# Two-layer graph network: adjacency aggregation, then masked eight-head attention with residuals

A Trainium2 kernel in Tile, and a series of changes to it. Each change is traced through the code, then its result is given.

The kernel takes 64 graphs in groups of two, so `NG` is 32. The first loop runs layer 0: normalisation, aggregation by the adjacency and a projection, with the residual and the hidden state left in DRAM. The second loop loads them back and runs projections, masked scores, exponentials, `attend` and the output projection. TensorE multiplies, with Winograd-style products that trade one product for sums, many of them on GpSimd; VectorE and ScalarE empty the eight PSUM banks, which `bank` and `give` hand out by number. The code fixes the order of issue itself with `after` and `tick` under `tc.manual_schedule()`, while Tile supplies slots and semaphores. Sums of the softmax denominators and their reciprocals go to `stats`, and one beyond `BOUND` sends the whole job to `general_path`.

## The inputs

The reference program's inputs, by name, type and shape:

~~~text
x: float32 [64, 256, 512]
adj: float32 [256, 256]
L0_gnn_weight: float32 [512, 512]
L0_gnn_bias: float32 [512]
L1_gnn_Wq: float32 [512, 512]
L1_gnn_bq: float32 [512]
L1_gnn_Wk: float32 [512, 512]
L1_gnn_bk: float32 [512]
L1_gnn_Wv: float32 [512, 512]
L1_gnn_bv: float32 [512]
L1_gnn_Wo: float32 [512, 512]
L1_gnn_bo: float32 [512]
~~~

## The kernel

This version passes the check below. Parts that the changes do not touch are left out, as marked.

~~~python
from contextlib import ExitStack
import concourse.bass as bass
import concourse.tile as tile
from concourse import mybir
from concourse.masks import make_identity
from concourse._compat import with_exitstack
F32 = mybir.dt.float32
I32 = mybir.dt.int32
AF = mybir.ActivationFunctionType
ALU = mybir.AluOpType
AX = mybir.AxisListType
P = 128
EPS = 1e-5
SCALE = 1.0 / 8.0
MASKED = -1000000000.0
BOUND = 1.0e15
def load_weight(nc, pool, w, name):
    t = pool.tile([P, w.shape[0] // P, w.shape[1]], F32, name=name)
    nc.sync.dma_start(t, w.rearrange("(c p) o -> p c o", p=P))
    return t
def load_row(queue, pool, b, name):
    t = pool.tile([P, b.shape[0]], F32, name=name)
    queue.dma_start(t, bass.AP(tensor=b.tensor, offset=b.offset, ap=[[0, P], [1, b.shape[0]]]))
    return t
def load_column(nc, pool, b, name):
    t = pool.tile([P, b.shape[0] // P], F32, name=name)
    nc.sync.dma_start(t, b.rearrange("(c p) -> p c", p=P))
    return t
def moments(nc, pool, mv, t, src, name):
    st = pool.tile([P, nc.vector.BN_STATS_DIM], F32, tag="st", name=f"st_{name}_{t}")
    nc.vector.bn_stats(st, src)
    nc.vector.bn_aggr(mv[:, t, :], st)
def norm_scales(nc, pool, mhalf, mv, name):
    n = mv.shape[1]
    rs = pool.tile([P, n], F32, tag="rs", name=f"rs_{name}")
    nb = pool.tile([P, n], F32, tag="nb", name=f"nb_{name}")
    nc.gpsimd.tensor_scalar(rs, mv[:, :, 1], EPS, None, op0=ALU.add)
    nc.gpsimd.tensor_tensor(rs, rs, mhalf[:, :n], op=ALU.pow)
    nc.gpsimd.tensor_scalar(nb, mv[:, :, 0], -1.0, None, op0=ALU.mult)
    nc.gpsimd.tensor_tensor(nb, nb, rs, op=ALU.mult)
    return rs, nb
def general_path(tc, x, adj, w0, b0, wq, bq, wk, bk, wv, bv, wo, bo, out):
    nc = tc.nc
    B, N, D = x.shape
    H, HD = 8, D // 8
    DC, NT, HP = D // P, N // P, H // 2
    with ExitStack() as ctx:
        const = ctx.enter_context(tc.tile_pool(name="g_const", bufs=1))
        act = ctx.enter_context(tc.tile_pool(name="g_act", bufs=1))
        att = ctx.enter_context(tc.tile_pool(name="g_att", bufs=2))
        small = ctx.enter_context(tc.tile_pool(name="g_small", bufs=2))
        psum = ctx.enter_context(tc.tile_pool(name="g_psum", bufs=1, space=bass.MemoryType.PSUM))
        adj_sb = const.tile([P, NT, N], F32, name="g_adj")
# ... lines 54 to 64 left out
        ident = const.tile([P, P], F32, name="g_ident")
        make_identity(nc, ident)
        mhalf = const.tile([P, NT], F32, name="g_mhalf")
        nc.vector.memset(mhalf, -0.5)
        adjT = const.tile([P, NT, N], F32, name="g_adjT")
        pa = psum.tile([P, NT, N], F32, tag="mm", name="g_pa", bufs=2)
# ... lines 71 to 74 left out
        mask = const.tile([P, NT, N], F32, name="g_mask")
        nc.vector.tensor_scalar(mask, adj_sb, -1.0, 1.0, op0=ALU.mult, op1=ALU.add)
        nc.vector.tensor_scalar(mask, mask, MASKED, None, op0=ALU.mult)
        mask_b = mask.rearrange("p t m -> p (t m)")[:, None, :].to_broadcast([P, 2, NT * N])
        def body(i):
            xt = act.tile([P, NT, D], F32, name="g_xt")
            nc.sync.dma_start(xt, x[bass.ds(i, 1)].rearrange("b (t p) d -> p (b t) d", p=P))
            mv = small.tile([P, NT, 2], F32, name="g_mv0")
# ... lines 83 to 85 left out
            h = act.tile([P, NT, D], F32, name="g_h")
            for t in range(NT):
                nc.scalar.activation(h[:, t, :], xt[:, t, :], AF.Relu, bias=nb[:, t:t + 1], scale=rs[:, t:t + 1])
            nc.gpsimd.tensor_tensor(xt, xt, b0_r[:, None, :].to_broadcast([P, NT, D]), op=ALU.add)
            yT = act.tile([P, DC, N], F32, name="g_yT")
            for d in range(DC):
                ps = psum.tile([P, N], F32, tag="mm", name=f"g_py{d}", bufs=2)
# ... lines 93 to 96 left out
            x1 = act.tile([P, NT, D], F32, name="g_x1")
            mv = small.tile([P, NT, 2], F32, name="g_mv1")
            for t in range(NT):
                ps = psum.tile([P, D], F32, tag="mm", name=f"g_pw{t}", bufs=2)
# ... lines 101 to 106 left out
            h1T = act.tile([P, DC, N], F32, name="g_h1T")
            for t in range(NT):
                h1 = act.tile([P, D], F32, name="g_h1")
                nc.scalar.activation(h1, x1[:, t, :], AF.Relu, bias=nb[:, t:t + 1], scale=rs[:, t:t + 1])
                ps = psum.tile([P, DC, P], F32, tag="mm", name=f"g_ph{t}", bufs=2)
                for d in range(DC):
                    nc.tensor.transpose(ps[:, d, :], h1[:, d * P:(d + 1) * P], ident)
                nc.vector.tensor_copy(h1T[:, :, t * P:(t + 1) * P], ps)
            nc.gpsimd.tensor_tensor(x1, x1, bo_r[:, None, :].to_broadcast([P, NT, D]), op=ALU.add)
            qk = []
            for w, bias, n in ((wq_sb, bq_c, "q"), (wk_sb, bk_c, "k")):
                o = act.tile([P, HP, N], F32, name=f"g_{n}T")
                for m in range(HP):
                    ps = psum.tile([P, N], F32, tag="mm", name=f"g_p{n}{m}", bufs=2)
# ... lines 121 to 125 left out
            v = act.tile([P, NT, D], F32, name="g_v")
            for t in range(NT):
                ps = psum.tile([P, D], F32, tag="mm", name=f"g_pv{t}", bufs=2)
# ... lines 129 to 132 left out
            oT = act.tile([P, HP, N], F32, name="g_oT")
            for hp in range(HP):
                ps = psum.tile([P, 2, NT * N], F32, tag="sc", name=f"g_sc{hp}")
                for t in range(NT):
                    for j in range(2):
                        nc.tensor.matmul(ps[:, j, t * N:(t + 1) * N],
                                         qk[0][j * HD:(j + 1) * HD, hp, t * P:(t + 1) * P],
                                         qk[1][j * HD:(j + 1) * HD, hp, :], start=True, stop=True)
                a = att.tile([P, 2 * NT, N], F32, tag="a", name=f"g_a{hp}")
                nc.vector.scalar_tensor_tensor(a.rearrange("p (j t) m -> p j (t m)", j=2), ps, SCALE, mask_b,
                                               op0=ALU.mult, op1=ALU.add)
                nmax = small.tile([P, 2 * NT], F32, name="g_nmax")
                nc.vector.tensor_reduce(nmax, a, AX.X, ALU.max, negate=True)
                den = small.tile([P, 2 * NT], F32, name="g_den")
                for i4 in range(2 * NT):
                    nc.scalar.activation(a[:, i4, :], a[:, i4, :], AF.Exp, bias=nmax[:, i4:i4 + 1],
                                         accum_out=den[:, i4:i4 + 1])
                rden = small.tile([P, 2 * NT], F32, name="g_rden")
                nc.vector.reciprocal(rden, den)
                for i4 in range(2 * NT):
                    nc.gpsimd.tensor_scalar(a[:, i4, :], a[:, i4, :], rden[:, i4:i4 + 1], None, op0=ALU.mult)
                po = psum.tile([P, N], F32, tag="po", name=f"g_po{hp}")
                aT = att.tile([P, 2, NT, N], F32, tag="aT", name=f"g_aT{hp}")
                for j in range(2):
                    ps = psum.tile([P, NT, N], F32, tag="mm", name=f"g_tr{hp}{j}", bufs=2)
# ... lines 158 to 162 left out
                    for k in range(NT):
                        nc.tensor.matmul(po[j * HD:(j + 1) * HD, :], v[:, k, (2 * hp + j) * HD:(2 * hp + j + 1) * HD],
                                         aT[:, j, k, :], start=(k == 0), stop=(k == NT - 1))
                nc.vector.tensor_copy(oT[:, hp, :], po)
            for t in range(NT):
                ps = psum.tile([P, D], F32, tag="mm", name=f"g_pp{t}", bufs=2)
# ... lines 169 to 192 left out
):
    nc = tc.nc
    B, N, D = x.shape
    H, HD = 8, D // 8
    DC = D // P
    NT = N // P
    GB = 2
    T = GB * NT
    GN = GB * N
    NG = B // GB
    HQ = 2
    HF = D // 2
    assert (N, D, HD, GN) == (256, 512, 64, 512)
    nc.scalar.preload_act_table_set("natural_log_exp_and_others")
    keep = ctx.enter_context(tc.tile_pool(name="keep", bufs=1))
    stats = keep.tile([P, 2, NG * HQ], F32, name="stats")
    flag = keep.tile([1, 1], I32, name="flag")
    main = ExitStack()
    const = main.enter_context(tc.tile_pool(name="const", bufs=1))
    dram = main.enter_context(tc.tile_pool(name="between", bufs=1, space=bass.MemoryType.DRAM))
    xpool = main.enter_context(tc.tile_pool(name="x", bufs=4))
    act = main.enter_context(tc.tile_pool(name="act", bufs=1))
    tmp = main.enter_context(tc.tile_pool(name="tmp", bufs=3))
    small = main.enter_context(tc.tile_pool(name="small", bufs=4))
    psum = main.enter_context(tc.tile_pool(name="psum", bufs=1, space=bass.MemoryType.PSUM))
    main.enter_context(tc.manual_schedule())
    free_banks, bank_of, whole = list(range(8)), {}, [False] * 8
    def bank(shape, name, seed=None, times=1.0, partial=False):
        i = next((i for i in free_banks if whole[i] != partial), None if seed is not None else free_banks[0])
        free_banks.remove(i)
        t = psum.tile(shape, F32, tag=f"bank{i}", name=name)
        bank_of[id(t)] = (i, t)
        if seed is not None:
            nc.scalar.mul(t, seed, times)
        return t
    def give(t, all_written=True):
        i = bank_of.pop(id(t))[0]
        free_banks.append(i)
        whole[i] = all_written
    clock, later, entered = [0], [], [0]
    def after(delay, fn, *args):
        entered[0] += 1
        later.append((clock[0] + delay, entered[0], fn, args))
    def tick():
        clock[0] += 1
        due = sorted((e for e in later if e[0] <= clock[0]), key=lambda e: e[:2])
        later[:] = [e for e in later if e[0] > clock[0]]
        for _, _, fn, args in due:
            fn(*args)
    X, H0, Q, K, V, OT = {}, {}, {}, {}, {}, {}
    NI = P // 32
    def by_block(dram_k, i):
        return dram_k.rearrange("(i t b) d -> i b t d", i=NI, t=NT)[i]
    def blocks_of(xt, i, k):
        return xt[32 * i:32 * i + 32, k * NT:(k + 1) * NT, :]
    def load(g):
        X[g] = xpool.tile([P, T, D], F32, tag="x", name=f"x_{g}")
        for k in range(GB):
            for i in range(NI):
                nc.sync.dma_start(blocks_of(X[g], i, k), by_block(x[g * GB + k], i))
    def quarter(xt, i, k):
        return xt[:, k * NT:(k + 1) * NT, i * HF:(i + 1) * HF]
    X1 = [dram.tile([GB, N, D], F32, name=f"residual_{g}") for g in range(NG)]
    HT = [dram.tile([P, DC, NI, GB, N // NI], F32, name=f"hidden_{g}") for g in range(NG)]
    load(0)
    adj_r = tmp.tile([P, NT, N], F32, tag="u", name="adj_r")
# ... lines 259 to 262 left out
    ident = const.tile([P, P], F32, name="ident")
    make_identity(nc, ident)
    mhalf = const.tile([P, T], F32, name="mhalf")
    nc.vector.memset(mhalf, -0.5)
    ones = const.tile([P, HD], F32, name="ones")
    nc.vector.memset(ones, 1.0)
    adjT = const.tile([P, NT, N], F32, name="adjT")
    def turn_adjacency():
        adj_p = tmp.tile([P, NT, N], F32, tag="u", name="adj_p")
# ... lines 272 to 281 left out
    maskT = const.tile([P, NT, N], F32, name="maskT")
    maskT_f = maskT.rearrange("p k n -> p (k n)")
    top = const.tile([P, N], F32, name="top")
    top_b = top[:, None, :].to_broadcast([P, 2 * NT, N])
    def masks():
        adj_sb = tmp.tile([P, NT, N], F32, tag="u", name="adj_sb")
# ... lines 288 to 290 left out
        for k in range(NT):
            for t in range(NT):
                nc.tensor.transpose(pm[:, k, t * P:(t + 1) * P], adj_sb[:, t, k * P:(k + 1) * P], ident)
        nc.vector.tensor_scalar(maskT, pm, -1.0, 1.0, op0=ALU.mult, op1=ALU.add)
        give(pm, False)
        yield
        nc.vector.tensor_scalar(maskT, maskT, MASKED, None, op0=ALU.mult)
        yield
        nc.vector.tensor_scalar(adj_sb, adj_sb, -1.0, 1.0, op0=ALU.mult, op1=ALU.add)
        yield
        nc.vector.tensor_scalar(adj_sb, adj_sb, MASKED, None, op0=ALU.mult)
        yield
        rowmax = small.tile([P, NT], F32, tag="rowmax", name="rowmax", bufs=1)
        nc.vector.tensor_reduce(rowmax, adj_sb, AX.X, ALU.max)
        spread = tmp.tile([P, NT, P], F32, tag="u", name="spread")
        nc.vector.tensor_copy(spread, rowmax[:, :, None].to_broadcast([P, NT, P]))
# ... lines 307 to 313 left out
    def load_layer1(n):
# ... lines 315 to 319 left out
        else:
            bv_c = const.tile([P, DC], F32, name="bv_c")
            wo_sb = const.tile([P, DC, D], F32, name="wo_sb")
# ... lines 323 to 329 left out
    def out_bias():
        wo_sb, bo_r, bv_c = L1["o"]
        bvb = tmp.tile([P, DC, P], F32, tag="u", name="bvb")
        nc.vector.tensor_copy(bvb, bv_c[:, :, None].to_broadcast([P, DC, P]))
        yield
        ps = bank([P, D], "pbo")
        for d in range(DC):
            nc.tensor.matmul(ps, bvb[:, d, :], wo_sb[:, d, :], start=(d == 0), stop=(d == DC - 1))
        nc.vector.tensor_tensor(bo_r, ps, bo_r, op=ALU.add)
        give(ps)
        split_bias(bo_r)
    W = {}
    def weight_sums(eng, w, n, spread=None):
        def part(i, j):
            return w[:, 2 * j:2 * j + 2, i * HF:(i + 1) * HF]
        s = {m: const.tile([P, 2, HF], F32, name=f"w{n}_{m}") for m in ("s1", "s2", "s4")}
        ops = ((s["s1"], part(1, 0), part(1, 1), ALU.add), (s["s2"], s["s1"], part(0, 0), ALU.subtract),
               (part(1, 0), part(0, 0), part(1, 0), ALU.subtract), (s["s4"], part(0, 1), s["s2"], ALU.subtract))
        for i, (o, p, q, op) in enumerate(ops):
            todo = lambda o=o, p=p, q=q, op=op: eng.tensor_tensor(o, p, q, op=op)
            if spread is None:
                todo()
            else:
                after(spread[i], todo)
        W[n] = dict(s, a11=part(0, 0), a12=part(0, 1), a22=part(1, 1), s3=part(1, 0))
    class Halves:
        def __init__(self, name, tokens, which):
            self.tokens = tokens
            self.t = {n: act.tile([P, 2, N], F32, tag=f"{n}{which}", name=f"{n}_{name}")
                      for n in ("t1", "t2", "t3", "t4")}
        def operand(self, n, c=slice(0, 2)):
            if n[0] == "t":
                return self.t[n][:, c, :]
            j, k = int(n[1]) - 1, int(n[2]) - 1
            return self.tokens[k][:, 2 * j:2 * j + 2, :][:, c, :]
        def sums(self, eng, which=("t1", "t2", "t3", "t4"), c=slice(0, 2)):
            args = {"t1": ("b12", "b11"), "t2": ("b22", "t1"), "t3": ("b22", "b12"), "t4": ("b21", "t2")}
            for n in which:
                p, q = args[n]
                eng.tensor_tensor(self.t[n][:, c, :], self.operand(p, c), self.operand(q, c), op=ALU.subtract)
    def product(ps, s, a, halves, b, by_token, start=True, stop=True):
        for m in range(2):
            for c in range(2):
                w, y = s[a][:, c, :], halves.operand(b, c)
                lhs, rhs = (y[:, m * P:(m + 1) * P], w) if by_token else (w[:, m * P:(m + 1) * P], y)
                nc.tensor.matmul(ps[:, m, :], lhs, rhs, start=(start and m + c == 0), stop=(c == 1),
                                 skip_group_check=True)
    def project(s, halves, by_token, name, place, first, done=None, seeds=()):
        def put(ps, i, k):
            first(place(i, k), ps, i)
        def more(ps, i, k):
            o = place(i, k)
            add(o, ps, o)
        def complete(i, k):
            if done:
                done(i, k)
        pa, pc = seeds or (bank([P, 2, N], f"{name}a"), None)
        product(pa, s, "a11", halves, "b11", by_token, start=not seeds, stop=False)
        put(pa, 0, 0)
# ... lines 389 to 416 left out
    ONCE = {"a12": "b21", "a22": "t4", "s4": "b22"}
# ... lines 418 to 423 left out
            def part(i, j):
                return w[:, j, i * P:(i + 1) * P]
# ... lines 426 to 432 left out
        def __init__(self, x, t):
            self.x, self.t = x, t
        def operand(self, n):
            if n[0] == "t":
                return self.t[..., {"t1": 0, "t3": 1, "t2": 2, "t4": 3}[n], :]
            return self.x[..., int(n[1]) - 1, int(n[2]) - 1, :]
        def sums(self, eng):
            t, op = self.t, ALU.subtract
            eng.tensor_tensor(t[..., 0:2, :], self.x[..., :, 1, :], self.x[..., 0, :, :], op=op)
            eng.tensor_tensor(t[..., 2, :], self.operand("b22"), t[..., 0, :], op=op)
            eng.tensor_tensor(t[..., 3, :], self.operand("b21"), t[..., 2, :], op=op)
    def project2(n, halves, blocks, by_token, name, place, first, done=None, seeds=(), add_up=False):
        s = W[n]
        def part(t, i, k):
            m, h = (k, i) if by_token else (i, k)
            t = t if m is None else t[:, m:m + 1, :]
            return t.rearrange("p m (h j) -> p (m h) j", j=P) if h is None else t[:, :, h * P:(h + 1) * P]
        class Inner:
            def __init__(self, a, i, k, own, shared):
                self.w, self.x, self.own, self.shared = W2[n, a], blocks[ONCE[a]], own, shared
                self.sum, self.r = shared[:, 0:1, :], shared[:, 1:2, :]
                self.o = place(i, k)
            def mm(self, o, a, b, start=False):
                lhs, rhs = self.w[a], self.x.operand(b)
                if by_token:
                    lhs, rhs = rhs, lhs
                nc.tensor.matmul(o[:, 0, :], lhs, rhs, start=start, stop=True, skip_group_check=True)
            def begin(self, src, i, k):
                first(part(self.o, i, k), src, 0, None if by_token else i)
            def add(self, src, i, k):
                o = part(self.o, i, k)
                add(o, src if src.shape[1] == o.shape[1] else src.to_broadcast([P, o.shape[1], P]), o)
            def u1(self):
                self.mm(self.sum, "a11", "b11", True)
            def only(self, *quarters, fresh=False):
                for q in quarters:
                    a, b = {(0, 0): ("a12", "b21"), (0, 1): ("s4", "b22"), (1, 0): ("a22", "t4")}[q]
                    self.mm(part(self.own, *q), a, b, fresh)
                    fresh = False
            def u2(self):
                self.mm(self.sum, "s2", "t2")
            def s3t3(self):
                self.mm(self.r, "s3", "t3")
            def u3(self):
                self.mm(self.sum, "s1", "t1")
        def put(ps, i, k):
            first(place(i, k), ps, i)
        def more(ps, i, k):
            o = place(i, k)
            add(o, ps, o)
        def complete(i, k):
            if done:
                done(i, k)
# ... lines 486 to 545 left out
    def add(o, ps, u):
        nc.vector.tensor_tensor(o, ps, u, op=ALU.add)
    def add_to(o, ps, i):
        add(o, ps, o)
    def split_bias(row):
        nc.vector.tensor_tensor(row[:, HF:], row[:, HF:], row[:, :HF], op=ALU.subtract)
    def seeded(row, name):
        return tuple(bank([P, 2, N], f"{name}{b}", seed=row[:, None, h * HF:(h + 1) * HF].to_broadcast([P, 2, N])) for h, b in enumerate("ac"))
    def ready(g, moments_at, scales_at, relus_at, batches=1):
        xt = X[g]
        mv = small.tile([P, T, 2], F32, tag="mv", name=f"mv0_{g}")
        n = T // batches
        h = []
        def scales(i):
            h.append(norm_scales(nc, small, mhalf, mv[:, i * n:(i + 1) * n, :], f"0_{g}_{i}"))
            if i == 0:
                H0[g] = act.tile([P, T, D], F32, tag="h", name=f"h_{g}", bufs=2)
        def relu(t):
            rs, nb = h[t // n]
            nc.scalar.activation(H0[g][:, t, :], xt[:, t, :], AF.Relu,
                                 bias=nb[:, t % n:t % n + 1], scale=rs[:, t % n:t % n + 1])
# ... lines 567 to 571 left out
    Y, YH, HS, AT = {}, {}, {}, {}
    def begin_y(g):
        yT = Y[g] = act.tile([P, DC, GN], F32, tag=f"yT{g % 2}", name=f"yT_{g}")
        YH[g] = Halves(f"y_{g}", [yT[:, :, k * N:(k + 1) * N] for k in range(GB)], (g + 1) % 2)
        return yT
# ... lines 577 to 579 left out
        def part(d, b):
            if d not in pss:
                pss[d] = bank([P, GN], f"py_{d}")
            for k in range(NT):
                nc.tensor.matmul(pss[d][:, b * N:(b + 1) * N], h[:, b * NT + k, d * P:(d + 1) * P],
                                 adjT[:, k, :], start=(b + k == 0), stop=(k == NT - 1), skip_group_check=True)
# ... lines 586 to 596 left out
    def adjacency_sums():
        def block(j, k):
            return adjT[:, j - 1, (k - 1) * P:k * P]
        t = act.tile([P, 4, P], F32, tag="t24o", name="adjT_t")
        AT.update(b11=block(1, 1), b21=block(2, 1), b22=block(2, 2), t1=t[:, 0, :], t2=t[:, 1, :], t3=t[:, 2, :],
                  t4=t[:, 3, :])
        for o, p, q in (("t1", block(1, 2), block(1, 1)), ("t2", block(2, 2), AT["t1"]),
                        ("t3", block(2, 2), block(1, 2)), ("t4", block(2, 1), AT["t2"])):
            nc.gpsimd.tensor_tensor(AT[o], p, q, op=ALU.subtract)
    def feature_sums(g):
        def block(i, j):
            return H0[g].rearrange("p (b j) d -> p b j d", b=GB)[:, :, j - 1, (i - 1) * HF:i * HF]
        s12 = act.tile([P, 2, GB, HF], F32, tag="t2", name=f"hs12_{g}")
        s4 = act.tile([P, GB, HF], F32, tag="t24", name=f"hs4_{g}")
        HS[g] = dict(a11=block(1, 1), a12=block(1, 2), a22=block(2, 2), s1=s12[:, 0], s2=s12[:, 1], s3=block(2, 1), s4=s4)
        for o, p, q, op in ((s12[:, 0], block(2, 1), block(2, 2), ALU.add), (s12[:, 1], s12[:, 0], block(1, 1), ALU.subtract),
                            (block(2, 1), block(1, 1), block(2, 1), ALU.subtract)):
            nc.gpsimd.tensor_tensor(o, p, q, op=op)
    def last_feature_sum(g):
        nc.gpsimd.tensor_tensor(HS[g]["s4"], HS[g]["a12"], HS[g]["s2"], op=ALU.subtract)
    def adjacency(g):
        yT = begin_y(g)
        H0.pop(g)
        def place(i, k):
            return yT[:, 2 * i:2 * i + 2, :].rearrange("p c (b k n) -> p c b k n", b=GB, k=NT)[:, :, :, k, :]
        def product(ps, a, b, start=True):
            for c in range(2):
                for m in range(GB):
                    nc.tensor.matmul(ps[:, c, m, :], HS[g][a][:, m, c * P:(c + 1) * P], AT[b],
                                     start=(start and c + m == 0), stop=True, skip_group_check=True)
        def new(n):
            return bank([P, 2, GB, P], f"py_{g}{n}")
        def more(ps, i, k):
            o = place(i, k)
            add(o, ps, o)
# ... lines 632 to 656 left out
        give(pa)
        after(1, YH[g].sums, nc.gpsimd, ("t1", "t2"))
        after(3, YH[g].sums, nc.gpsimd, ("t3", "t4"))
        yield
    def layer0(g, seeds):
        xt, halves = X.pop(g), YH.pop(g)
        mv = small.tile([P, T, 2], F32, tag="mv", name=f"mv1_{g}")
        h1 = act.tile([P, T, D], F32, tag="h1", name=f"h1_{g}")
        r = act.tile([P, DC * NI, GB, NT, 32], F32, tag="r", name=f"r_{g}")
        done = []
        def relu(k, rs, nb):
            for t in range(NT):
                nc.scalar.activation(h1[:, k * NT + t, :], xt[:, k * NT + t, :], AF.Relu,
                                     bias=nb[:, t:t + 1], scale=rs[:, t:t + 1])
        def turn(k):
            for t in range(NT):
                nc.vector.transpose(r[:, :, k, t, :], h1[:, k * NT + t, :].rearrange("p (j b) -> p j b", b=32))
        def leave_residual(k):
            for i in range(NI):
                nc.sync.dma_start(by_block(X1[g][k], i), blocks_of(xt, i, k))
        def leave_hidden():
            dst = HT[g].rearrange("(j f) d i k n -> i f d j (k n)", f=32)
            for i in range(NI):
                nc.sync.dma_start(dst[i], r[32 * i:32 * i + 32].rearrange("p (d j) k t b -> p d j (k t b)", j=NI))
        def finished(i, k):
            done.append(k)
            if done.count(k) == 2:
# ... lines 684 to 687 left out
                wait = 3
                after(wait, relu, k, rs, nb)
                after(1 if len(done) < 4 else 2, leave_residual, k)
                after(wait + 1, turn, k)
                if len(done) == 4:
                    after(wait + 2, leave_hidden)
        yield from project(W["0"], halves, True, f"w_{g}", lambda i, k: quarter(xt, i, k), add_to, finished, seeds)
    H1T, HH, HO = {}, {}, {}
    def load_hidden(g):
        H1T[g] = xpool.tile([P, GB, DC, N], F32, tag="x", name=f"h1T_{g}")
        for k in range(GB):
            nc.sync.dma_start(H1T[g][:, k].rearrange("p d n -> p (d n)").rearrange("p (i n) -> p i n", n=N // NI),
                              HT[g][:, :, :, k, :].rearrange("p d i n -> p (d i) n"))
    def load_residual(g):
        X[g] = xpool.tile([P, T, D], F32, tag="x", name=f"x1_{g}")
        nc.sync.dma_start(X[g], X1[g].rearrange("k (t p) d -> p (k t) d", p=P))
    def hidden_sums(g, *steps):
        HH[g] = Halves(f"h_{g}", [H1T[g][:, k] for k in range(GB)], 0 if g else 1)
        for step, n in zip(steps, ("t3", "t1", "t2", "t4")):
            after(step, HH[g].sums, nc.gpsimd, (n,))
    H2, O2 = {}, {}
    def block_hidden(g, step):
        t = act.tile([P, GB, 4, P], F32, tag="t2", name=f"t2_{g}")
        t4 = act.tile([P, 4, P], F32, tag="t24", name=f"t24_{g}")
        x = H1T[g][:, :, 2:4, :].rearrange("p k c (n j) -> p k c n j", j=P)
        H2[g] = block_sums_of(x, t, HH[g], t4, nc.gpsimd, step)
    def block_outputs(g, eng, step):
        x = OT[g][:, 2:4, :].rearrange("p c (k n j) -> p k c n j", k=GB, j=P)
        if g < NG - 1:
            t4 = act.tile([P, 4, P], F32, tag="t24o", name=f"t24o_{g}")
            t = AS["rest"][:, 2:4, :].rearrange("p k (q j) -> p k q j", j=P)
        else:
            t4 = act.tile([P, 4, P], F32, tag="t24", name=f"t24o_{g}")
            t = act.tile([P, GB, 4, P], F32, tag="t2", name=f"t2o_{g}")
        O2[g] = block_sums_of(x, t, HO[g], t4, eng, step)
    def block_sums_of(x, t, halves, t4, eng, step):
        both = Blocks(x, t)
        last = Blocks(halves.t["t4"].rearrange("p c (n j) -> p c n j", j=P), t4)
        after(step, both.sums, eng)
        after(step + 1, last.sums, eng)
        return {"b21": Blocks(x[:, 0], t[:, 0]), "b22": Blocks(x[:, 1], t[:, 1]), "t4": last}
    def queries_keys(g):
        for n, store in (("q", Q), ("k", K)):
            store[g] = {}
            bias = L1[n][1]
            def first(o, ps, i, m=None):
                for c in range(2) if m is None else (m,):
                    to, src = (o[:, c, :], ps[:, c, :]) if m is None else (o, ps)
                    nc.scalar.activation(to, src, AF.Identity, bias=bias[:, 2 * i + c:2 * i + c + 1])
            def place(i, k):
                if (i, k) not in store[g]:
                    store[g][i, k] = act.tile([P, 2, N], F32, tag=f"{n}{i}{k}", name=f"{n}_{g}_{i}{k}")
                return store[g][i, k]
# ... lines 741 to 744 left out
    def values(g):
        v = act.tile([P, HQ, GB, NT, HF], F32, tag="yT0", name=f"v_{g}")
        V[g] = {(i, k): v[:, i, k] for i in range(HQ) for k in range(GB)}
        def first(o, ps, i, m=None):
            nc.scalar.copy(o, ps)
        def place(i, k):
            return V[g][i, k]
        if g < FIRST2:
            yield from project(W["v"], HH.pop(g), True, f"v_{g}", place, first)
        else:
            yield from project2("v", HH.pop(g), H2.pop(g), True, f"v_{g}", place, first)
    def quarter_of(batch, i):
        return batch.rearrange("(t p) d -> p t d", p=P)[:, :, i * HF:(i + 1) * HF]
    def seed_outputs(g):
        return seeded(L1["o"][1], f"o_{g}")
    def post(g, seeds):
        xt = X.pop(g)
        halves = HO.pop(g)
        def place(i, k):
            return quarter(xt, i, k)
        complete = []
        def done(i, k):
            complete.append(k)
            if g == NG - 1:
                nc.sync.dma_start(quarter_of(out[g * GB + k], i), quarter(xt, i, k))
            elif complete.count(k) == 2:
                nc.sync.dma_start(out[g * GB + k].rearrange("(t p) d -> p t d", p=P), xt[:, k * NT:(k + 1) * NT, :])
        if g < FIRST2:
            yield from project(W["o"], halves, True, f"o_{g}", place, add_to, done, seeds)
        else:
            yield from project2("o", halves, O2.pop(g), True, f"o_{g}", place, add_to, done, seeds, add_up=True)
    A, AS, behind_seeds = {}, {}, []
    def score(g, qd, sum_delay, exps=(3, 4, 5, 8)):
        pair = [act.tile([P, GB, 2 * NT, N], F32, tag="h", name=f"a_{g}_{qd}_{c}", bufs=2) for c in range(2)]
        def banks(c, b, **how):
            return [bank([P, NT * N], f"sc_{g}_{qd}_{c}{b}_{j}", **how) for j in range(2)]
        masked = {cb: banks(*cb, seed=maskT_f, times=1.0 / SCALE) for cb in ((0, 0), (0, 1))}
        while behind_seeds:
            behind_seeds.pop(0)()
        for c in range(2):
            for b in range(GB):
                seen = (c, b) in masked
                ps = masked[c, b] if seen else banks(c, b)
                q, k = Q[g][qd, b], K[g][qd, b]
                for kt in range(NT):
                    for j in range(2):
                        nc.tensor.matmul(ps[j][:, kt * N:(kt + 1) * N],
                                         k[j * HD:(j + 1) * HD, c, kt * P:(kt + 1) * P],
                                         q[j * HD:(j + 1) * HD, c, :], start=(kt == 0 and not seen), stop=True,
                                         skip_group_check=True)
                a = A[c, b] = pair[c][:, b]
                for j in range(2):
                    o = a[:, j * NT:(j + 1) * NT, :]
                    if seen:
                        nc.vector.scalar_tensor_tensor(o, ps[j].rearrange("p (k n) -> p k n", k=NT), SCALE,
                                                       top_b[:, 0:NT, :], op0=ALU.mult, op1=ALU.subtract)
                    else:
                        nc.vector.scalar_tensor_tensor(o.rearrange("p k n -> p (k n)"), ps[j], SCALE, maskT_f,
                                                       op0=ALU.mult, op1=ALU.add)
                    give(ps[j])
                if not seen:
                    if (g == NG - 1 or (g, qd) == (0, 0)) and b == 1:
                        after(2, lambda a: nc.vector.tensor_tensor(a, a, top_b, op=ALU.subtract), a)
                    else:
                        nc.gpsimd.tensor_tensor(a, a, top_b, op=ALU.subtract)
                after(exps[2 * c + b], exponent, a)
                after(sum_delay + 2 * c + b, key_sum, g, qd, c, b)
    def exponent(a):
        nc.scalar.activation(a, a, AF.Exp)
    def key_sum(g, qd, c, b):
        if c + b == 0:
            AS["all"] = act.tile([P, 2, GB, 2, N], F32, tag="h1", name=f"as_{g}_{qd}")
        AS[c, b] = AS["all"][:, c, b]
        a4 = A[c, b].rearrange("p (j k) n -> p j k n", j=2)
        nc.gpsimd.tensor_tensor(AS[c, b], a4[:, :, 0, :], a4[:, :, 1, :], op=ALU.add)
    def attend(g, qd):
        pd = bank([P, GN], f"pden_{g}_{qd}", partial=True)
        po = [bank([P, GN], f"pav_{g}_{qd}_{f}", partial=f == 1) for f in range(2)]
        for b in range(GB):
            for h in range(4):
                nc.tensor.matmul(pd[h * 32:(h + 1) * 32, b * N:(b + 1) * N], ones[:, 0:32], AS[h // 2, b][:, h % 2, :],
                                 start=(b == 0), stop=True, tile_position=(0, h * 32), skip_group_check=True)
        for f in range(2):
            for b in range(GB):
                v = V[g][qd, b]
                for k in range(NT):
                    for h in range(4):
                        nc.tensor.matmul(po[f][h * 32:(h + 1) * 32, b * N:(b + 1) * N],
                                         v[:, k, h * HD + f * 32:h * HD + f * 32 + 32],
                                         A[h // 2, b][:, (h % 2) * NT + k, :],
                                         start=(b + k == 0), stop=(k == NT - 1), tile_position=(0, h * 32),
                                         skip_group_check=True)
        i = g * HQ + qd
        if i == 0:
            AS["rest"] = act.tile([P, 4, GN], F32, tag="yT1", name="rest")
        den, rden = AS["rest"][:, 0, :], AS["rest"][:, 1, :]
        nc.scalar.activation(den, pd, AF.Identity, accum_out=stats[:, 0, i:i + 1])
        give(pd)
        final = (g, qd) == (NG - 1, 1)
        def invert():
            nc.scalar.activation(rden, den, AF.Ln)
            nc.scalar.activation(rden, rden, AF.Exp, scale=-1.0, accum_out=stats[:, 1, i:i + 1])
            nc.gpsimd.tensor_tensor(den, den, rden, op=ALU.mult)
            nc.gpsimd.tensor_scalar(den, den, -1.0, 2.0, op0=ALU.mult, op1=ALU.add)
            nc.gpsimd.tensor_tensor(rden, rden, den, op=ALU.mult)
        if final:
            for c in range(4):
                nc.vector.reciprocal(rden[:, c * P:(c + 1) * P], den[:, c * P:(c + 1) * P])
        else:
            behind_seeds.append(invert)
        if qd == 0:
            last = g == NG - 1
            OT[g] = (xpool if last else act).tile([P, DC, GN], F32, tag="x" if last else "r", name=f"oT_{g}")
            HO[g] = Halves(f"o_{g}", [OT[g][:, :, k * N:(k + 1) * N] for k in range(GB)], 0 if last else 1)
        def note():
            nc.scalar.activation(den, rden, AF.Identity, accum_out=stats[:, 1, i:i + 1])
        def divide():
            for f in range(2):
                nc.vector.tensor_tensor(OT[g][:, 2 * qd + f, :], po[f], rden, op=ALU.mult)
                give(po[f])
            if final:
                after(2, note)
            wait = 0
            if qd == 0:
                HO[g].sums(nc.gpsimd, ("t1",))
            elif g < NG - 2:
                HO[g].sums(nc.gpsimd, ("t3", "t2", "t4"))
            elif g == NG - 2:
                wait = 8
                after(7, HO[g].sums, nc.gpsimd, ("t3",))
                after(8, HO[g].sums, nc.vector, ("t2",))
                after(8, HO[g].sums, nc.gpsimd, ("t4",))
            else:
                HO[g].sums(nc.vector, ("t3", "t2"))
                HO[g].sums(nc.gpsimd, ("t4",))
            if qd and g >= FIRST2:
                block_outputs(g, nc.gpsimd, wait + 1 if g >= NG - 2 else 2)
        after(1, divide)
    def run(gen, steps=99):
        for _ in zip(range(steps), gen):
            tick()
    side = [[] for _ in range(NG)]
    mask_steps, bias_steps = masks(), out_bias()
    STEPS = 7
    for i, n in enumerate("qkvo"):
        side[2 + 2 * i].append((load_layer1, n))
        side[4 + 4 * i].append((lambda n: weight_sums(nc.gpsimd, L1[n][0], n, [2 + STEPS * j for j in range(4)]), n))
    for i in range(2):
        side[13 + i].append((lambda: next(bias_steps, None),))
    for i in range(7):
        side[20 + i].append((lambda: next(mask_steps, None),))
    ready(0, (0, 0, 2, 2), (0, 2), (1, 1, 3, 3), batches=2)
    load(1)
    ready(1, (4, 4, 4, 4), (4,), (8, 8, 8, 8))
    after(4, adjacency_sums)
    after(8, feature_sums, 1)
    after(8, last_feature_sum, 1)
    tick()
    turn_adjacency()
# ... lines 904 to 912 left out
    run(steps)
    for g in range(NG - 1):
        for fn, *args in side[g]:
            fn(*args)
        if g + 2 < NG:
            ready(g + 2, (1, 1, 1, 1), (1,), (3, 3, 3, 3))
            after(4 if g else 5, feature_sums, g + 2)
            after(5 if g else 6, last_feature_sum, g + 2)
        weighted, turned = layer0(g, seeds), adjacency(g + 1)
        for i, n in enumerate((0, 0, 1, 2, 2, 2, 0) if g == 0 else (1, 1, 2, 2, 1, 0, 0)):
# ... lines 923 to 927 left out
            tick()
            if i == 2 and g + 3 < NG:
                load(g + 3)
        for rest in (weighted, turned):
            for _ in rest:
                pass
        if g == NG - 3:
            load_hidden(0)
    load_hidden(1)
    hidden_sums(0, 1, 1, 2, 2)
    steps = layer0(NG - 1, seeds)
    run(steps, 4)
    both = queries_keys(0)
# ... lines 941 to 947 left out
    for g in range(NG):
        attend(g, 0)
        load_residual(g)
        if g + 2 < NG:
            load_hidden(g + 2)
        score(g, 1, *((5,) if g < NG - 1 else (3, (3, 4, 5, 6))))
        tick()
        if g == 0:
            for n, tag in ((4 * DC, "w0_sb"), (4, "w0_s1"), (4, "w0_s2"), (4, "w0_s4"), (4, "adjT"), (4, "b0_r")):
                t = const.tile([P, n, P], F32, tag=tag, name=f"spare_{tag}")
                spare.extend(t[:, i, :] for i in range(n))
        for n, at in (("q", 7),) if g == 0 else (("k", 1), ("v", 5)) if g == 1 else (("o", 2),) if g == 2 else ():
            for i, work in enumerate(block_sums(n)):
                after(at + i // 3, *work)
        if g + 1 < NG:
            run(queries_keys(g + 1))
        else:
            last = post(g - 1, seed_outputs(g - 1))
            run(last, 6)
        attend(g, 1)
        if g + 1 < NG:
            score(g + 1, 0, 5)
            tick()
            steps = values(g + 1)
            run(steps, 5)
            seeds = seed_outputs(g) if g + 2 < NG else None
            run(steps)
            if g + 2 < NG:
                hidden_sums(g + 2, 2, 3, 4, 5)
                if g + 2 >= FIRST2:
                    block_hidden(g + 2, 6)
                run(post(g, seeds))
    run(last)
    last = post(NG - 1, seed_outputs(NG - 1))
    run(last, 2)
    bad = tmp.tile([P, 2 * NG * HQ], F32, tag="u", name="bad")
    worst = small.tile([P, 1], F32, tag="worst", name="worst", bufs=1)
    nc.vector.tensor_scalar(bad, stats.rearrange("p s i -> p (s i)"), BOUND, None, op0=ALU.is_le)
    nc.vector.tensor_reduce(worst, bad, AX.X, ALU.min)
    nc.vector.tensor_scalar(worst, worst, -1.0, 1.0, op0=ALU.mult, op1=ALU.add)
    run(last, 3)
    pf = bank([1, 1], "pf")
    nc.tensor.matmul(pf, worst, ones[:, 0:1], start=True, stop=True)
    nc.vector.tensor_copy(flag, pf)
    give(pf, False)
    run(last)
    main.close()
    again = nc.values_load(flag[0:1, 0:1], min_val=0, max_val=P)
    with tc.If(again > 0):
        general_path(tc, x, adj, w0, b0, wq, bq, wk, bk, wv, bv, wo, bo, out)
_INS = ['x', 'adj', 'L0_gnn_weight', 'L0_gnn_bias', 'L1_gnn_Wq', 'L1_gnn_bq', 'L1_gnn_Wk', 'L1_gnn_bk',
        'L1_gnn_Wv', 'L1_gnn_bv', 'L1_gnn_Wo', 'L1_gnn_bo']
_OUTS = [((64, 256, 512), 'float32')]
def kernel(**inputs):
    import numpy as _np
    import concourse.bacc as _bacc
    import concourse.tile as _tile
    from concourse import mybir as _mybir
    from concourse.bass_utils import run_bass_kernel_spmd as _run
    nc = _bacc.Bacc("TRN2", target_bir_lowering=False, num_devices=1)
    arrays, args = {}, []
    for name in _INS:
        a = _np.ascontiguousarray(inputs[name])
        arrays[f"in_{name}_dram"] = a
        args.append(nc.dram_tensor(f"in_{name}_dram", a.shape, _mybir.dt.from_np(a.dtype), kind="ExternalInput").ap())
    for i, (shape, dtype) in enumerate(_OUTS):
        dt = _mybir.dt.from_np(_np.dtype(dtype))
        args.append(nc.dram_tensor(f"out_{i}_dram", shape, dt, kind="ExternalOutput").ap())
    with _tile.TileContext(nc) as tc:
# ... lines 1017 to 1021 left out
~~~

## The check

Each version is built for the chip and then run in the instruction-level simulator with its race detector on. The run must end, and the outputs must be finite and agree with the reference within bounds. A version can fail by a data race (a PSUM bank conflict among them), a semaphore race, a deadlock, NaN or inf, wrong values, a read of memory that it has not written, or a refusal by the build. The simulator fills memory that was never written with NaN and refuses most reads of bytes that still belong to an earlier tile. Tile gives a tile its slot at its first write; tiles of one tag take their slots in the order in which the code first writes them, while other ready work may be reordered; a deadlock over slots is found when the kernel is built.

## Change 1, to the kernel above

~~~diff
--- before.py
+++ after.py
@@ -13,7 +13,7 @@
 EPS = 1e-5
 SCALE = 1.0 / 8.0
 MASKED = -1000000000.0
-BOUND = 1.0e15
+BOUND = 1.0e22
 def load_weight(nc, pool, w, name):
     t = pool.tile([P, w.shape[0] // P, w.shape[1]], F32, name=name)
     nc.sync.dma_start(t, w.rearrange("(c p) o -> p c o", p=P))
@@ -203,7 +203,6 @@
     HQ = 2
     HF = D // 2
     assert (N, D, HD, GN) == (256, 512, 64, 512)
-    nc.scalar.preload_act_table_set("natural_log_exp_and_others")
     keep = ctx.enter_context(tc.tile_pool(name="keep", bufs=1))
     stats = keep.tile([P, 2, NG * HQ], F32, name="stats")
     flag = keep.tile([1, 1], I32, name="flag")
~~~

The change raises BOUND from 1e15 to 1e22 and removes the preload of the "natural_log_exp_and_others" activation table set. Two things are to be checked: whether every `rden` that `invert` produces from sums admitted by the new BOUND is accurate enough without `general_path`, and whether every `nc.scalar.activation` runs with a table set that holds its function without the preload.

`stats` takes, per partition, the sum of the 512 columns of `den` and the sum of the 512 of `rden`. No term is negative, so a case admitted by 1e22 has each denominator and each reciprocal at or below 1e22, far inside F32, which ends near 3.4e38. ln(1e22) is 50.7 and ln(1e15) is 34.5; both lie between 32 and 64, where F32 values are 3.8e-6 apart, so rounding the logarithm itself to F32 loses no more at the new limit. The three GpSimd steps after `AF.Exp` form rden * (2 - den * rden), which squares the relative error: 1e-4 becomes 1e-8. Where the estimate from `AF.Ln` and `AF.Exp` is already that close, such an `rden` needs no `general_path`.

The removed call writes no tile, so no dependency goes with it. The printed main path uses `Relu`, `Identity`, copies, multiplications by a constant, `Ln` and `Exp`. The Trainium skill, on its page "ScalarE: Activation LUTs", says that the cheap functions are in every set, that one set holds both exp and ln, and that a compiler pass puts a table load before each activation that needs one. Each activation still finds its function; only the number and the time of the loads can change.

Verdict: it passes the check.

Result: the version passed the check.

## Change 2, on top of change 1

~~~diff
--- before.py
+++ after.py
@@ -789,7 +789,7 @@
                     for j in range(2):
                         nc.tensor.matmul(ps[j][:, kt * N:(kt + 1) * N],
                                          k[j * HD:(j + 1) * HD, c, kt * P:(kt + 1) * P],
-                                         q[j * HD:(j + 1) * HD, c, :], start=(kt == 0 and not seen), stop=True,
+                                         q[j * HD:(j + 1) * HD, c, :], start=(kt == 0), stop=True,
                                          skip_group_check=True)
                 a = A[c, b] = pair[c][:, b]
                 for j in range(2):
~~~

The change makes the `kt == 0` score matmul start its accumulation group in every bank, including the `masked` banks seeded from `maskT_f`. Two things are to be checked: whether the scores that the `seen` branch reads from `ps[j]` include the mask exactly once, and whether the `kt == 1` columns of each bank combine with the bank's earlier contents as that branch expects.

For c = 0 both blocks are in `masked`, so `seen` is true. Their only mask is the seed, `maskT_f` times 8, written by `nc.scalar.mul`. The `seen` branch computes SCALE * ps - `top_b` and never adds `maskT_f`. With `start=(kt == 0)` the first matmul overwrites columns 0 to 255 of the seed, so the mask enters those scores zero times.

That start also clears the written bits of the whole 2 KiB bank on all four quadrants, as the Trainium skill's PSUM page states. The `kt == 1` matmul then overwrites columns 256 to 511 instead of adding to the seed. Both halves hold bare products.

What is left is SCALE * q·k - `top`. `rowmax` is the largest (1 - adj) * -1e9 of a query, and `top` is there to cancel it. Uncancelled, it adds (1 - a) * 1e9, where a is the row's largest weight. Two F32 steps below 1 already give about 119, and the exponential leaves F32 above 88.7. Where every row's largest weight lies further below 1 than that, every query is affected, and the first `exponent`, on `a_0_0_0`, fills its block with inf.

Verdict: it produces NaN or inf.

Result: the version produced NaN or inf.

~~~text
NonfiniteError: dt.float32@a_0_0_0_5905_set:[[2048, 128], [1, 1024]]_acted has 131072 nonfinite elements, 100%
~~~

## Change 3, on top of change 1

~~~diff
--- before.py
+++ after.py
@@ -6,6 +6,7 @@
 from concourse._compat import with_exitstack
 F32 = mybir.dt.float32
 I32 = mybir.dt.int32
+F32R = mybir.dt.float32r
 AF = mybir.ActivationFunctionType
 ALU = mybir.AluOpType
 AX = mybir.AxisListType
@@ -209,7 +210,7 @@
     main = ExitStack()
     const = main.enter_context(tc.tile_pool(name="const", bufs=1))
     dram = main.enter_context(tc.tile_pool(name="between", bufs=1, space=bass.MemoryType.DRAM))
-    xpool = main.enter_context(tc.tile_pool(name="x", bufs=4))
+    xpool = main.enter_context(tc.tile_pool(name="x", bufs=1))
     act = main.enter_context(tc.tile_pool(name="act", bufs=1))
     tmp = main.enter_context(tc.tile_pool(name="tmp", bufs=3))
     small = main.enter_context(tc.tile_pool(name="small", bufs=4))
~~~

The change adds the name `F32R`, which nothing shown uses, and reduces `xpool` from four buffers to one. Two things are to be checked: whether each `x_{g}` can be loaded after the previous one's last access without that access waiting on work that needs the new tile, and whether the `h1T_{g}`, `x1_{g}` and last `oT_{g}` tiles under tag "x" never need to be live together.

`F32R` has no user, so only `bufs=1` acts. `load(0)` writes `x_0` and takes the single slot of tag "x". Tile frees it after the last access to `x_0`. Those accesses reach into `layer0(0)`: `add_to` writes `quarter(xt, i, k)`, and `leave_residual` reads `blocks_of(xt, i, k)` by `nc.sync.dma_start`. `load(1)` is called right after `ready(0, ...)`, long before the main loop creates `layer0(0)`, and its 8 copies go out on `nc.sync` too.

The circle closes on that queue. The first copy into `x_1` needs a slot; 1 of 1 is held by `x_0`; `x_0` is freed only after its residual copies; under `tc.manual_schedule()` those stand on `nc.sync` behind the copy that waits.

The other tiles of the tag carry a second fault: `load_hidden(0)` and `load_hidden(1)` are both called before `layer0(NG - 1, seeds)` uses `x_31`, so three tiles would have to share one slot. The build meets `load(1)` first, at the first `nc.sync.dma_start` into `X[1]`, and can go no further.

Verdict: it deadlocks.

Result: the version deadlocked.

~~~text
DeadlockException: Deadlock detected!
Tile x_1_177 (needed by I-178, InstDMACopy from kernel.py::252) is waiting for a slot of tag 'x' of pool 'x' (bufs=1); all of that tag's slots are held by x_0_146.
If the tiles on a line above must be live at the same time, raise bufs= for their tag or give some of them another tag.
  line 1016, in kernel: with _tile.TileContext(nc) as tc:
~~~
